# Earlier input and first-normalisation schedule with double-buffered Q/K weights, zero-filled input tiles, exact-width V matmuls and a reordered vector loop

A Trainium2 kernel in raw Bass, reviewed for correctness before it was run.

## The reference

~~~python
import numpy as np
import jax
import jax.numpy as jnp
def _softmax(x, axis=-1):
    return jax.nn.softmax(x, axis=axis)
def _gelu(x):
    return jax.nn.gelu(x, approximate=True)
def _silu(x):
    return jax.nn.silu(x)
def _sigmoid(x):
    return jax.nn.sigmoid(x)
def _layernorm(x, axis=-1, eps=1e-05):
    m = jnp.mean(x, axis=axis, keepdims=True)
    v = jnp.var(x, axis=axis, keepdims=True)
    return (x - m) / jnp.sqrt(v + eps)
def _scatter_add(tgt, idx, src, axis=0):
    return tgt.at[idx].add(src)
def _segment_sum(src, seg, n):
    return jax.ops.segment_sum(src, seg, n)
kernel_name = 'mk_conv_preact_d2_conv_nhwc384_r4_37ca4e'
def setup_inputs(seed: int=0):
    np.random.seed(seed)
    _w = jnp.asarray
    def _rec_inputs():
        import jax
        import jax.numpy as jnp
        _gk = jax.random.key(seed)
        x = -0.0001476 + 0.9999 * jax.random.normal(jax.random.fold_in(_gk, 1), (32, 56, 56, 96), jnp.float32)
        return x
    x = _rec_inputs()
    def _L0_conv_setup():
        import jax, jax.numpy as jnp
        import numpy as np
        WIN = 7
        SHIFT = 3
        HEADS = 12
        L = WIN * WIN
        def _relative_position_index():
            coords = np.stack(np.meshgrid(np.arange(WIN), np.arange(WIN), indexing='ij'))
            flat = coords.reshape(2, -1)
            rel = flat[:, :, None] - flat[:, None, :]
            rel = rel.transpose(1, 2, 0).astype(np.int64)
            rel[..., 0] += WIN - 1
            rel[..., 1] += WIN - 1
            rel[..., 0] *= 2 * WIN - 1
            return rel.sum(-1).reshape(-1)
        def _shift_mask(H, W):
            img = np.zeros((H, W), dtype=np.float32)
            slices = [(0, -WIN), (-WIN, -SHIFT), (-SHIFT, None)]
            cnt = 0
            for hs in slices:
                for ws in slices:
                    img[hs[0]:hs[1], ws[0]:ws[1]] = cnt
                    cnt += 1
            nH, nW = (H // WIN, W // WIN)
            mw = img.reshape(nH, WIN, nW, WIN).transpose(0, 2, 1, 3).reshape(nH * nW, L)
            diff = mw[:, :, None] - mw[:, None, :]
            return np.where(diff != 0, -100.0, 0.0).astype(np.float32)
        key = jax.random.key(seed)
        ks = jax.random.split(key, 6)
        C = 96
        return {'x': jax.random.normal(ks[0], (32, 56, 56, C), dtype=jnp.float32), 'qkv_w': jax.random.normal(ks[1], (3 * C, C), dtype=jnp.float32) * 0.02, 'qkv_b': jax.random.normal(ks[2], (3 * C,), dtype=jnp.float32) * 0.02, 'proj_w': jax.random.normal(ks[3], (C, C), dtype=jnp.float32) * 0.02, 'proj_b': jax.random.normal(ks[4], (C,), dtype=jnp.float32) * 0.02, 'rel_table': jax.random.normal(ks[5], ((2 * WIN - 1) ** 2, HEADS), dtype=jnp.float32) * 0.02}
    _L0_conv_all = _L0_conv_setup()
    _L0_conv_in = {k: v for k, v in _L0_conv_all.items() if k in ('qkv_w', 'qkv_b', 'proj_w', 'proj_b', 'rel_table')}
    del _L0_conv_all
    def _L1_conv_setup():
        import jax, jax.numpy as jnp
        import numpy as np
        WINDOW = (1, 5, 20)
        FILL = 1.0
        def box_sum(x, axis, w):
            if w == 1:
                return x
            lo = w // 2
            hi = w - lo - 1
            xm = jnp.moveaxis(x, axis, -1)
            shp = xm.shape
            xr = xm.reshape(-1, 1, shp[-1])
            k = jnp.ones((1, 1, w), x.dtype)
            y = jax.lax.conv_general_dilated(xr, k, window_strides=(1,), padding=[(lo, hi)])
            return jnp.moveaxis(y.reshape(shp), -1, axis)
        key = jax.random.key(seed)
        x = jax.random.normal(key, (2, 64, 64, 96), dtype=jnp.float32)
        return {'x': x}
    _L1_conv_all = _L1_conv_setup()
    _L1_conv_in = {k: v for k, v in _L1_conv_all.items() if k in ()}
    del _L1_conv_all
    return {'x': x, 'L0_conv_qkv_w': _L0_conv_in['qkv_w'], 'L0_conv_qkv_b': _L0_conv_in['qkv_b'], 'L0_conv_proj_w': _L0_conv_in['proj_w'], 'L0_conv_proj_b': _L0_conv_in['proj_b'], 'L0_conv_rel_table': _L0_conv_in['rel_table']}
def reference(x, L0_conv_qkv_w, L0_conv_qkv_b, L0_conv_proj_w, L0_conv_proj_b, L0_conv_rel_table):
    import jax
    import jax.numpy as jnp
    def _L0_conv_ref(x, qkv_w, qkv_b, proj_w, proj_b, rel_table):
        import jax, jax.numpy as jnp
        import numpy as np
        WIN = 7
        SHIFT = 3
        HEADS = 12
        L = WIN * WIN
        def _relative_position_index():
            coords = np.stack(np.meshgrid(np.arange(WIN), np.arange(WIN), indexing='ij'))
            flat = coords.reshape(2, -1)
            rel = flat[:, :, None] - flat[:, None, :]
            rel = rel.transpose(1, 2, 0).astype(np.int64)
            rel[..., 0] += WIN - 1
            rel[..., 1] += WIN - 1
            rel[..., 0] *= 2 * WIN - 1
            return rel.sum(-1).reshape(-1)
        def _shift_mask(H, W):
            img = np.zeros((H, W), dtype=np.float32)
            slices = [(0, -WIN), (-WIN, -SHIFT), (-SHIFT, None)]
            cnt = 0
            for hs in slices:
                for ws in slices:
                    img[hs[0]:hs[1], ws[0]:ws[1]] = cnt
                    cnt += 1
            nH, nW = (H // WIN, W // WIN)
            mw = img.reshape(nH, WIN, nW, WIN).transpose(0, 2, 1, 3).reshape(nH * nW, L)
            diff = mw[:, :, None] - mw[:, None, :]
            return np.where(diff != 0, -100.0, 0.0).astype(np.float32)
        N, H, W, C = x.shape
        d = C // HEADS
        nH, nW = (H // WIN, W // WIN)
        num_win = nH * nW
        idx = _relative_position_index()
        bias = rel_table[idx].reshape(L, L, HEADS).transpose(2, 0, 1)
        xs = jnp.roll(x, shift=(-SHIFT, -SHIFT), axis=(1, 2))
        xw = xs.reshape(N, nH, WIN, nW, WIN, C).transpose(0, 1, 3, 2, 4, 5)
        xw = xw.reshape(N * num_win, L, C)
        qkv = xw @ qkv_w.T + qkv_b
        qkv = qkv.reshape(N * num_win, L, 3, HEADS, d).transpose(2, 0, 3, 1, 4)
        q, k, v = (qkv[0], qkv[1], qkv[2])
        q = q * d ** (-0.5)
        attn = jnp.einsum('bhqd,bhkd->bhqk', q, k) + bias[None]
        mask = jnp.asarray(_shift_mask(H, W))
        attn = attn.reshape(N, num_win, HEADS, L, L) + mask[None, :, None]
        attn = attn.reshape(N * num_win, HEADS, L, L)
        attn = jax.nn.softmax(attn, axis=-1)
        out = jnp.einsum('bhqk,bhkd->bhqd', attn, v)
        out = out.transpose(0, 2, 1, 3).reshape(N * num_win, L, C)
        out = out @ proj_w.T + proj_b
        out = out.reshape(N, nH, nW, WIN, WIN, C).transpose(0, 1, 3, 2, 4, 5)
        out = out.reshape(N, H, W, C)
        out = jnp.roll(out, shift=(SHIFT, SHIFT), axis=(1, 2))
        return out
    def _L1_conv_ref(x):
        import jax, jax.numpy as jnp
        import numpy as np
        WINDOW = (1, 5, 20)
        FILL = 1.0
        def box_sum(x, axis, w):
            if w == 1:
                return x
            lo = w // 2
            hi = w - lo - 1
            xm = jnp.moveaxis(x, axis, -1)
            shp = xm.shape
            xr = xm.reshape(-1, 1, shp[-1])
            k = jnp.ones((1, 1, w), x.dtype)
            y = jax.lax.conv_general_dilated(xr, k, window_strides=(1,), padding=[(lo, hi)])
            return jnp.moveaxis(y.reshape(shp), -1, axis)
        w0, w1, w2 = WINDOW
        s = box_sum(box_sum(x, 1, w0), 2, w1)
        num = box_sum(s * s, 3, w2)
        d = box_sum(box_sum(box_sum(x * x, 1, w0), 2, w1), 3, w2)
        c0 = box_sum(jnp.ones((x.shape[1],), x.dtype), 0, w0)
        c1 = box_sum(jnp.ones((x.shape[2],), x.dtype), 0, w1)
        norm = c0[:, None] * c1[None, :]
        denum = d * norm[None, :, :, None]
        return jnp.nan_to_num(num / denum, nan=FILL)
    def _gn(v, G=32, eps=1e-05):
        B_, H_, W_, C_ = v.shape
        g = v.reshape(B_, H_, W_, G, C_ // G)
        m = jnp.mean(g, axis=(1, 2, 4), keepdims=True)
        s = jnp.var(g, axis=(1, 2, 4), keepdims=True)
        return ((g - m) / jnp.sqrt(s + eps)).reshape(v.shape)
    def _ln_c(v, eps=1e-06):
        m = jnp.mean(v, axis=-1, keepdims=True)
        s = jnp.var(v, axis=-1, keepdims=True)
        return (v - m) / jnp.sqrt(s + eps)
    def _ln_t(v, eps=1e-05):
        m = jnp.mean(v, axis=-1, keepdims=True)
        s = jnp.var(v, axis=-1, keepdims=True)
        return (v - m) / jnp.sqrt(s + eps)
    def _to_tokens(v):
        B_, H_, W_, C_ = v.shape
        return v.reshape(B_, H_ * W_, C_)
    def _from_tokens(t, like):
        return t.reshape(like.shape)
    x = x + _L0_conv_ref(_gn(x), L0_conv_qkv_w, L0_conv_qkv_b, L0_conv_proj_w, L0_conv_proj_b, L0_conv_rel_table)
    x = x + _L1_conv_ref(_gn(x))
    return x
_drawn_inputs = setup_inputs
def setup_inputs(seed=0):
    import zlib
    import numpy as np
    out = dict(_drawn_inputs(seed))
    spreads = {}
    factors = {'L0_conv_qkv_w': 8.0,
     'L0_conv_qkv_b': 8.0,
     'L0_conv_proj_w': 7.848,
     'L0_conv_proj_b': 2.868,
     'L0_conv_rel_table': 8.0}
    for name, (base, spread) in spreads.items():
        noise = np.random.default_rng([zlib.crc32(name.encode()), seed]).standard_normal(out[name].shape)
        drawn = base * np.exp(spread * noise) if base else spread * noise
        out[name] = jnp.asarray(drawn.astype(out[name].dtype))
    for name, factor in factors.items():
        out[name] = (out[name] * factor).astype(out[name].dtype)
    return out
~~~

## The kernel before

This version passed the check below.

Parts that the change does not touch are left out, as marked.

~~~python
from contextlib import ExitStack
import numpy as np
import concourse.bass as bass
from concourse import mybir
F32 = mybir.dt.float32
BF16 = mybir.dt.bfloat16
ALU = mybir.AluOpType
ACT = mybir.ActivationFunctionType
AX = mybir.AxisListType
IMAGES, SIDE, C = 32, 56, 96
WIN, SHIFT, HEADS = 7, 3, 12
L = WIN * WIN
D = C // HEADS
UNITS = SIDE // WIN
PAIRS = SIDE // WIN // 2
STEPS = UNITS * PAIRS
TOK = UNITS * L
HQ = 4
HG = HEADS // HQ
HP = HEADS // 2
HALF = HEADS // 2 * L
SC = HEADS * L
VC = 2 * (D + 1)
GRP = 3
EPS = 1e-5
TINY = 1e-36
ROWS2 = 2 * SIDE
TILES = 4
PW = SIDE + 4
GROUPS = SIDE // (2 * TILES)
GTOK = TILES * ROWS2
ALL_UNITS = IMAGES * UNITS
ALL_STEPS = IMAGES * STEPS
ALL_GROUPS = IMAGES * GROUPS
LOADS = UNITS
LOAD_AT, FILL_AT, STATS_AT, HIGH_AT, LOW_AT = -78, -50, -49, -27, -27
QK_AT, V_AT, O_AT, TURN_O_AT, PROJ_AT, X1_AT, X1_STATS_AT = -15, 0, 6, 7, 8, 9, 11
STAGE_AT = -10
QK_AHEAD, X_AHEAD = (1 - QK_AT) // 4, (2 - FILL_AT) // 4
Y_AT, PAIR_AT, FOUR_AT, BOX_AT = 45, 46, 47, 48
SQ_AT, DEEP_AT, WIDE_AT, RATIO_AT, OUT_AT, STORE_AT = 49, 50, 51, 52, 53, 54
NORM1 = dict(aggr=-21, mean=-20, dev=-20, var=-19, root=-19, scale=-18, weights=-16, high=-16, fold=-15)
NORM2 = dict(aggr=39, mean=40, dev=40, var=41, root=41, scale=42)
FIRST_SLOT, END_SLOT = LOAD_AT, STEPS * (IMAGES - 1) + 4 * GROUPS + STORE_AT
K_ID, K_ROLL, K_BAND, K_GRP = 0, 128, 240, 336
K_MASK = 432
K_HALF = K_MASK + 4 * L
K_WIDE = K_HALF + 2
QN = 64 + L
K_PICK = K_WIDE + ROWS2
K_N = K_PICK + QN
def shape_constants():
    k = np.zeros((128, K_N), np.float32)
    k[:, K_ID:K_ID + 128] = np.eye(128)
    for j in range(2 * SIDE):
        k[j // SIDE * SIDE + (j % SIDE + SHIFT) % SIDE, K_ROLL + j] = 1
    for c in range(C):
# ... lines 58 to 68 left out
    for last_row in range(2):
        for last_col in range(2):
            for w in range(2):
# ... lines 72 to 74 left out
                if last_col and w == 1:
                    cut |= region[1][:, None] != region[1][None, :]
                at = K_MASK + (2 * last_row + last_col) * L
                k[64 * w:64 * w + L, at:at + L] = np.where(cut, -100.0, 0.0)
    for h in range(2):
        k[64 * h:64 * h + L, K_HALF + h] = 1
    return k
def units(s, at):
    k = s - at
    return [k // 4] if k % 4 == 0 and 0 <= k // 4 < ALL_UNITS else []
def images(s, at):
    k = s - at
    return [k // STEPS] if k % STEPS == 0 and 0 <= k // STEPS < IMAGES else []
def group_of(k):
    m, v = divmod(k - DEEP_AT // 4, UNITS)
    return GROUPS * m + v if 0 <= m < IMAGES and v < GROUPS else None
def groups(s, at):
    k = s - at
    if k % 4:
        return []
    g = group_of(k // 4 + DEEP_AT // 4)
    return [] if g is None else [g]
def steps(j):
    return [j] if 0 <= j < ALL_STEPS else []
def build(nc, x, wT, bias_row, pT, pb_row, flipped, consts, out):
    ctx = ExitStack()
    with ctx:
        def sb(name, shape, dt=F32):
            return ctx.enter_context(nc.sbuf_tensor(name, shape, dt))
        def psum(name, shape):
            return ctx.enter_context(nc.psum_tensor(name, shape, F32))
        def signal(name):
            return ctx.enter_context(nc.semaphore(name))
        K = sb("K", [128, K_N])
        ident = K[:, K_ID:K_ID + 128]
        roll = K[:, K_ROLL:K_ROLL + 2 * SIDE]
        band = K[0:C, K_BAND:K_BAND + C]
        group = K[0:C, K_GRP:K_GRP + C]
        half_of = K[:, K_HALF:K_HALF + 2]
        pick = K[0:QN, K_PICK:K_PICK + QN]
        wide_count = K[0:ROWS2, K_WIDE:K_WIDE + ROWS2]
        WT = sb("WT", [C + 1, 3 * C])
        DG = sb("DG", [C + 1, C + 1])
        WH = sb("WH", [C + 1, 2 * C], BF16)
        WL = sb("WL", [C + 1, 2 * C], BF16)
        WHV = [sb(f"WHV{i}", [C + 1, C], BF16) for i in range(2)]
        WLV = [sb(f"WLV{i}", [C + 1, C], BF16) for i in range(2)]
        PT = sb("PT", [C + 1, C])
        table = [sb(f"table{i}", [128, SC]) for i in range(4)]
        tok_in = [sb(f"tok_in{i}", [2 * SIDE, 4, C]) for i in range(LOADS)]
        X = [sb(f"X{i}", [C, UNITS * TOK]) for i in range(2)]
        XH = sb("XH", [C + 1, UNITS * TOK + 16], BF16)
        XL = sb("XL", [C + 1, UNITS * TOK + 16], BF16)
        qn = [[sb(f"qn{p}{i}", [C, 2 * TOK], BF16) for i in range(2)] for p in "hl"]
        kn = [[sb(f"kn{p}{i}", [C, 2 * TOK], BF16) for i in range(2)] for p in "hl"]
        QS = [sb(f"QS{i}", [128, HG, 2 * TOK + 16], BF16) for i in range(2)]
        KS = sb("KS", [128, HG, 2 * TOK], BF16)
        KE = [sb(f"KE{i}", [128, HEADS, 2 * TOK], BF16) for i in range(2)]
        V = [sb(f"V{i}", [128, UNITS, HP, 2, D + 1]) for i in range(2)]
        T = [sb(f"T{i}", [128, HEADS, 64]) for i in range(4)]
        MX = [sb(f"MX{i}", [128, HEADS]) for i in range(4)]
        P32 = [sb(f"P32{i}", [128, HEADS, L]) for i in range(3)]
        bias_raw = P32[0][:, :, :].rearrange("p h k -> p (h k)").rearrange("p (k h) -> p k h", h=HEADS)
        rden = sb("rden", [128, PAIRS * HEADS])
        O = [sb(f"O{i}", [128, PAIRS, C]) for i in range(2)]
        OT = sb("OT", [C + 1, TOK])
        X1 = [sb(f"X1{i}", [C, SIDE * SIDE + 8]) for i in range(2)]
        Y = sb("Y", [C, 2 * TILES, PW])
# ... lines 143 to 146 left out
        SQ = sb("SQ", [C, GTOK])
# ... lines 148 to 203 left out
        PE_LINKS, ACT_LINKS = (3, 2), (14, 11)
# ... lines 205 to 238 left out
        def _(sp):
            def load(U):
                m, u = divmod(U, UNITS)
                if U >= LOADS:
                    sp.wait_ge(xT_made, U - LOADS + 1)
                for h2, (t, n, row) in unit_runs(u):
                    src = x[m][row:row + 2 * n - 1:2, :, :].rearrange("t w c -> w t c")
                    sp.dma_start(tok_in[U % LOADS][SIDE * h2:SIDE * h2 + SIDE, t:t + n, :], src
                                 ).then_inc(loaded[U % LOADS], 16)
            def stage(S):
                b = S % 2
                sp.wait_ge(kl_made, 2 * S + 2)
                if S:
                    sp.wait_ge(staged, 16 * (3 * HG + HQ) * S)
                for r, part in enumerate((0, 0, 1)):
                    for gq in range(HG):
                        sp.dma_start(KS[r:128:4, gq, :], kn[part][b][32 * gq:32 * gq + 32, :]
                                     ).then_inc(k_stacked, 16)
                sp.wait_ge(ql_made, 2 * S + 2)
                if S >= 2:
                    sp.wait_ge(scores_made, 2 * PAIRS * (S - 1))
                for r, part in enumerate((0, 1, 0)):
                    for gq in range(HG):
                        sp.dma_start(QS[b][r:128:4, gq, 0:2 * TOK], qn[part][b][32 * gq:32 * gq + 32, :]
                                     ).then_inc(staged, 16)
                sp.wait_ge(k_stacked, 16 * 3 * HG * (S + 1))
                for i in range(HQ):
                    rows = slice(32 * i, 32 * i + 32)
                    sp.dma_start(KE[b][rows, i::HQ, :], KS[rows, :, :]).then_inc(staged, 16)
            def store(G):
                m, v = divmod(G, GROUPS)
                sp.wait_ge(out_made, G + 1)
                for h2, (t, n, row) in store_runs(v):
                    dst = out[m][row:row + 2 * n - 1:2, :, :].rearrange("t w c -> w t c")
                    sp.dma_start(dst, tok_out[G % 2][SIDE * h2:SIDE * h2 + SIDE, t:t + n, :]
                                 ).then_inc(stored[G % 2], 16)
            sp.dma_start(K[:, :], consts).then_inc(consts_in, 16)
            for U in range(UNITS):
                load(U)
            sp.dma_start(WT[0:C, :], wT).then_inc(consts_in, 16)
            sp.dma_start(WT[C:C + 1, :], bias_row).then_inc(consts_in, 16)
            sp.dma_start(PT[0:C, :], pT).then_inc(consts_in, 16)
            sp.dma_start(PT[C:C + 1, :], pb_row).then_inc(consts_in, 16)
            for i in range(2):
                sp.dma_start(tok_out[i][0:1, 0, :], pb_row).then_inc(stored[i], 16)
            sp.wait_ge(pool_fills, 1)
            for q in range(L):
                i, j = q // WIN, q % WIN
                src = flipped[WIN - 1 - i:2 * WIN - 1 - i, WIN - 1 - j:2 * WIN - 1 - j, :]
                sp.dma_start(bias_raw[q:q + 65:64, :, :].rearrange("p (i j) h -> p i (j h)", i=WIN),
                             src.rearrange("(o i) j h -> o i (j h)", o=1).broadcast_to([2, WIN, WIN * HEADS])
                             ).then_inc(bias_in, 16)
            sp.wait_ge(dve_fills, len(scores_operands))
            for s in range(FIRST_SLOT, END_SLOT + 1):
                for U in units(s, LOAD_AT):
                    if U >= UNITS:
                        load(U)
                for U in units(s, STAGE_AT - 4):
                    if U % 2:
                        stage(U // 2)
                for G in groups(s, STORE_AT):
                    store(G)
            for i in range(2):
                sp.wait_ge(stored[i], stores_before(ALL_GROUPS + (ALL_GROUPS - i) % 2))
        @block.tensor
        def _(pe):
            def turn_x(U):
                pe.wait_ge(loaded[U % LOADS], loads_before(U))
                k = U - X_AHEAD
                if k >= 0:
                    pe.wait_ge(v_kept, 2 * (k + 1))
                elif U:
                    pe.wait_ge(x_kept, U)
                for t in range(4):
                    n = 2 * SIDE if t < 3 else SIDE
                    mm = pe.transpose(bankA[0:C, 2 * SIDE * t:2 * SIDE * t + n], tok_in[U % LOADS][0:n, t, :],
                                      roll[0:n, 0:n])
                mm.then_inc(xT_made, 1)
            def project(dst, col, u, done):
                xs = slice(TOK * u, TOK * u + TOK)
                pe.matmul(dst[0:C, 0:TOK], WH[:, col:col + C], XH[:, xs], start=True, stop=False)
                pe.matmul(dst[0:C, 0:TOK], WH[:, col:col + C], XL[:, xs], start=False, stop=False)
                pe.matmul(dst[0:C, 0:TOK], WL[:, col:col + C], XH[:, xs], start=False, stop=True
                          ).then_inc(done, 1)
            def qk(U):
                m, u = divmod(U, UNITS)
                if u == 0:
                    pe.wait_ge(folded, 2 * m + 1)
                pe.wait_ge(xl_made, U + 1)
                if U >= QK_AHEAD + 2:
                    pe.wait_ge(x1_made, U - QK_AHEAD - 1)
                elif U:
                    pe.wait_ge(ql_made, U)
                project(bankB, 0, u, q_made)
                G = group_of(U - QK_AHEAD - 1)
                if G is not None:
                    pe.wait_ge(out_made, G + 1)
                elif U:
                    pe.wait_ge(kl_made, U)
                project(bankC, C, u, k_made)
            def values(U):
                m, u = divmod(U, UNITS)
                if u == 0:
                    pe.wait_ge(folded, 2 * m + 2)
                pe.wait_ge(xl_made, min(U + 2, ALL_UNITS) if u < UNITS - 1 else U + 1)
                if U >= 2:
                    pe.wait_ge(o_kept, U - 1)
                else:
                    pe.wait_ge(x_kept, U + X_AHEAD)
                for w in range(2):
                    for p in range(PAIRS):
                        at = TOK * u + L * (2 * p + w)
                        xh, xl = XH[:, at:at + 64], XL[:, at:at + 64]
                        col = (2 * p + w) * C // 2
                        for part, (lhs, rhs) in enumerate(((xh, WHV), (xh, WLV), (xl, WHV))):
                            for h in range(2):
                                wv = rhs[m % 2][:, :].rearrange("c (a h d) -> c a h d", h=2, d=D)
                                mm = pe.matmul(bankA[64 * h:64 * h + 64, col:col + C // 2], lhs, wv[:, :, h, :],
                                               start=(part == 0), stop=(part == 2))
                mm.then_inc(v_made, 1)
            def scores(j):
                U, p = divmod(j, PAIRS)
                u = U % UNITS
                if j % (2 * PAIRS) == 0:
                    pe.wait_ge(staged, 16 * (3 * HG + HQ) * (U // 2 + 1))
                if j:
                    pe.wait_ge(biased, j)
                Q, E = QS[u // 2 % 2], KE[u // 2 % 2]
                for w in range(2):
                    at = TOK * (u % 2) + L * (2 * p + w)
                    for gq, h0, h1 in ((0, 0, 4), (1, 4, 6), (1, 6, 8), (2, 8, 12)):
                        bank, col = divmod(h0 * L, HALF)
                        mm = pe.matmul(pS[64 * w:64 * w + 64, bank, col:col + (h1 - h0) * L],
                                       Q[:, gq, at:at + 64], E[:, h0:h1, at:at + L], start=True, stop=True)
                mm.then_inc(scores_made, 1)
            def turn_scores(j):
                pe.wait_ge(shifted, j + 1)
                if j:
                    pe.wait_ge(p_made, j)
                for h in range(HP):
                    c, at = divmod(h, HP // 2)
                    mm = pe.transpose(pP[:, c, QN * at:QN * at + QN], T[j % 4][0:QN, 2 * h:2 * h + 2, :], pick)
                mm.then_inc(turned, 1)
            def times_v(j):
                U, p = divmod(j, PAIRS)
# ... lines 384 to 388 left out
                for h in range(HP):
                    col = VC * (HP * p + h)
                    for w in range(2):
                        mm = pe.matmul(pO[64 * w:64 * w + L, col:col + VC], P32[j % 3][:, 2 * h + w, :],
                                       V[U % 2][:, 2 * p + w, h, :, :], start=True, stop=True)
                mm.then_inc(pv_made, 1)
            def turn_o(U):
                pe.wait_ge(o_made, U + 1)
# ... lines 397 to 402 left out
                for p in range(PAIRS):
                    mm = pe.transpose(bankA[0:C, QN * p:QN * p + QN], O[U % 2][0:QN, p, :], pick)
                mm.then_inc(oT_made, 1)
            def project_o(U):
                pe.wait_ge(o_kept, U + 1)
                G = group_of(U + 1)
                if G is not None:
                    pe.wait_ge(ratio_made, G + 1)
                elif U + 1 + QK_AHEAD < ALL_UNITS:
                    pe.wait_ge(ql_made, U + 2 + QK_AHEAD)
                pe.matmul(bankB[0:C, 0:TOK], PT[:, :], OT[:, :], start=True, stop=True).then_inc(proj_made, 1)
            def norm_mean(m, which):
                pe.wait_ge(norm_aggr[which], m + 1)
                wait_for_values(m, which, "mean")
                pe.matmul(bankA[0:C, 0:1], group, mv[which][:, 0:1], start=True, stop=True
                          ).then_inc(norm_pe[which], 1)
# ... lines 419 to 422 left out
            def norm_weights(m):
                pe.wait_ge(norm_act[0], ACT_LINKS[0] * m + 12)
                wait_for_values(m, 0, "weights")
                pe.matmul(bankA[0:C + 1, 0:3 * C], DG[:, :], WT[:, :], start=True, stop=True
                          ).then_inc(norm_pe[0], 1)
# ... lines 428 to 430 left out
            def wait_for_statistics(s):
# ... lines 432 to 435 left out
                for m in images(s - 2, NORM1["weights"]):
                    pe.wait_ge(folded, 2 * m + 2)
            def deep_squares(G):
                k = STEPS * (G // GROUPS) // 4 + G % GROUPS + DEEP_AT // 4
# ... lines 440 to 446 left out
                for t in range(TILES):
                    mm = pe.matmul(bankB[0:ROWS2, C * t:C * t + C], SQ[:, ROWS2 * t:ROWS2 * t + ROWS2], band,
                                   start=True, stop=True)
                mm.then_inc(csq_made, 1)
            def wide_squares(G):
                pe.wait_ge(csq_kept, G + 1)
                pe.matmul(bankB[0:ROWS2, 0:TILES * C], wide_count, csq[:, :], start=True, stop=True
                          ).then_inc(den_made, 1)
            def deep_y(G):
# ... lines 456 to 461 left out
                for t in range(TILES):
                    mm = pe.matmul(bankC[0:ROWS2, C * t:C * t + C], ybox2[:, ROWS2 * t:ROWS2 * t + ROWS2], band,
                                   start=True, stop=True)
                mm.then_inc(num_made, 1)
            def turn_x1(G):
                m, v = divmod(G, GROUPS)
                pe.wait_ge(numt_made, G + 1)
                for t in range(TILES):
                    at = ROWS2 * (TILES * v + t)
                    mm = pe.transpose(bankC[0:ROWS2, C * t:C * t + C], X1[m % 2][0:C, at:at + ROWS2],
                                      ident[0:C, 0:C])
                mm.then_inc(x1T_made, 1)
            pe.wait_ge(consts_in, 16 * 5)
            pe.wait_ge(dve_fills, len(scores_operands) + 1)
# ... lines 476 to 508 left out
        def _(act):
            act.preload_act_table_set("natural_log_exp_and_others")
            def keep_x(U):
# ... lines 512 to 515 left out
                src = bankA[0:C, 0:TOK].rearrange("c (i w j) -> c i w j", i=WIN, w=UNITS)
                act.activation(win_order(X[m % 2][:, TOK * u:TOK * u + TOK]), src, ACT.Copy).then_inc(x_kept, 1)
            def high_qk(U):
                b, s = U // 2 % 2, slice(TOK * (U % 2), TOK * (U % 2) + TOK)
                act.wait_ge(q_made, U + 1)
                if U >= 4:
                    act.wait_ge(staged, 16 * (3 * HG + HQ) * (U // 2 - 1))
                act.activation(qn[0][b][:, s], bankB[0:C, 0:TOK], ACT.Copy).then_inc(qh_made, 1)
                act.wait_ge(k_made, U + 1)
                act.activation(kn[0][b][:, s], bankC[0:C, 0:TOK], ACT.Copy).then_inc(kh_made, 1)
            def keep_v(U):
                act.wait_ge(v_made, U + 1)
# ... lines 528 to 541 left out
            def keep_o(U):
# ... lines 543 to 545 left out
                src = bankA[0:C, 0:PAIRS * QN].rearrange("c (a q) -> c a q", q=QN)[:, :, 0:2 * L]
                act.activation(OT[0:C, :].rearrange("c (a q) -> c a q", q=2 * L), src, ACT.Copy
                               ).then_inc(o_kept, 1)
            def norm_link(m, which, k, ins):
                ins.then_inc(norm_act[which], 1)
                act.wait_ge(norm_act[which], ACT_LINKS[which] * m + k)
            def norm_deviation(m, which):
                gw = g[which]
                act.wait_ge(norm_pe[which], PE_LINKS[which] * m + 1)
                norm_link(m, which, 1, act.activation(gw[:, MINUS_MEAN:MINUS_MEAN + 1], bankA[0:C, 0:1], ACT.Copy,
                                                      scale=-1.0))
                norm_link(m, which, 2, act.activation(gw[:, DEV:DEV + 1], bankA[0:C, 0:1], ACT.Identity,
                                                      scale=-1.0, bias=mv[which][:, 0:1]))
                norm_link(m, which, 3, act.activation(gw[:, V2:V2 + 1], gw[:, DEV:DEV + 1], ACT.Identity,
                                                      scale=gw[:, DEV:DEV + 1], bias=mv[which][:, 1:2]))
            def norm_root(m, which):
                gw = g[which]
                act.wait_ge(norm_pe[which], PE_LINKS[which] * m + 2)
                norm_link(m, which, 4, act.activation(gw[:, VE:VE + 1], bankA[0:C, 0:1], ACT.Identity,
                                                      bias=epsilon[:, 0:1]))
                norm_link(m, which, 5, act.activation(gw[:, LN:LN + 1], bankA[0:C, 0:1], ACT.Ln,
                                                      bias=epsilon[:, 0:1]))
            def norm_scale(m, which):
                gw = g[which]
                def col(i):
                    return gw[:, i:i + 1]
                norm_link(m, which, 6, act.activation(col(R0), col(LN), ACT.Exp, scale=-0.5))
                norm_link(m, which, 7, act.activation(col(SQR), col(R0), ACT.Square))
                norm_link(m, which, 8, act.activation(col(SQV), col(SQR), ACT.Identity, scale=col(VE)))
                norm_link(m, which, 9, act.activation(col(NW), col(SQV), ACT.Identity, scale=-0.5,
                                                      bias=one_half[:, 0:1]))
                if which and m:
                    act.wait_ge(sq_made, GROUPS * m)
                norm_link(m, which, 10, act.activation(col(RS), col(R0), ACT.Identity, scale=col(NW)))
                if which:
                    norm_link(m, 1, 11, act.activation(col(NB), col(MINUS_MEAN), ACT.Identity, scale=col(RS)))
                else:
                    norm_link(m, 0, 11, act.activation(DG[0:C, C:C + 1], col(MINUS_MEAN), ACT.Identity,
                                                       scale=col(RS)))
                    norm_link(m, 0, 12, act.activation(DG[0:C, 0:C], ident[0:C, 0:C], ACT.Identity, scale=col(RS)))
            def high_weights(m):
                act.wait_ge(norm_pe[0], PE_LINKS[0] * m + 3)
                if m:
                    act.wait_ge(k_made, UNITS * m)
                norm_link(m, 0, 13, act.activation(WH[:, :], bankA[0:C + 1, 0:2 * C], ACT.Copy))
                if m >= 2:
                    act.wait_ge(v_made, UNITS * (m - 1))
                norm_link(m, 0, 14, act.activation(WHV[m % 2][:, :], bankA[0:C + 1, 2 * C:3 * C], ACT.Copy))
            def normalise(G):
                m, v = divmod(G, GROUPS)
                x1 = X1[m % 2][:, GTOK * v:GTOK * v + GTOK].rearrange("c (r w) -> c r w", w=SIDE)
                if v == 0:
                    act.wait_ge(wrapped, (UNITS + 1) * (m + 1))
                if G:
                    act.wait_ge(ybox_step, 3 * G)
                act.activation(Y[:, :, 2:2 + SIDE], x1, ACT.Identity,
                               bias=g[1][:, NB:NB + 1], scale=g[1][:, RS:RS + 1]).then_inc(y_made, 1)
            def square(G):
                m, v = divmod(G, GROUPS)
                if G:
                    act.wait_ge(csq_made, G)
                act.activation(SQ[:, :], X1[m % 2][:, GTOK * v:GTOK * v + GTOK], ACT.Square,
                               bias=g[1][:, NB:NB + 1], scale=g[1][:, RS:RS + 1]).then_inc(sq_made, 1)
            def square_box(G):
                act.wait_ge(ybox_step, 3 * G + 3)
# ... lines 611 to 613 left out
            def keep_squares(G):
                act.wait_ge(csq_made, G + 1)
                if G:
                    act.wait_ge(den_made, G)
                act.activation(csq[:, :], bankB[0:ROWS2, 0:TILES * C], ACT.Copy).then_inc(csq_kept, 1)
            def invert(G):
                act.wait_ge(den_made, G + 1)
                if G:
                    act.wait_ge(numt_made, G)
                act.activation(rd[:, :], bankB[0:ROWS2, 0:TILES * C], ACT.Ln, bias=tiny[0:ROWS2, 0:1]
                               ).then_inc(ln_made, 1)
                act.wait_ge(ln_made, G + 1)
                act.activation(rd[:, :], rd[:, :], ACT.Exp, scale=-1.0).then_inc(rd_made, 1)
            act.wait_ge(ones_ended, 1)
            act.wait_ge(dve_setup, 3)
# ... lines 629 to 659 left out
        def _(dve):
# ... lines 661 to 679 left out
            def low_k(U):
                b, s = U // 2 % 2, slice(TOK * (U % 2), TOK * (U % 2) + TOK)
                dve.wait_ge(kh_made, U + 1)
                dve.tensor_tensor(kn[1][b][:, s], bankC[0:C, 0:TOK], kn[0][b][:, s], ALU.subtract
                                  ).then_inc(kl_made, 1)
            got = pO[:, 0:PAIRS * HP * VC].rearrange("p (a d) -> p a d", d=D + 1)
# ... lines 686 to 697 left out
            def add_residual(U):
                m, u = divmod(U, UNITS)
                dve.wait_ge(proj_made, U + 1)
                if m >= 2:
                    dve.wait_ge(x1T_made, GROUPS * (m - 2) + min(u, GROUPS - 1) + 1)
                dst = X1[m % 2][0:C, TOK * u + SHIFT:TOK * u + SHIFT + TOK].rearrange("c (i w j) -> c i w j", i=WIN, j=WIN)
                src = bankB[0:C, 0:TOK].rearrange("c (w i j) -> c i w j", w=UNITS, i=WIN)
                dve.tensor_tensor(dst, src, win_order(X[m % 2][:, TOK * u:TOK * u + TOK]), ALU.add
                                  ).then_inc(x1_made, 1)
            def stats_of_x1(U):
                m, u = divmod(U, UNITS)
                dve.wait_ge(x1_made, U + 1)
                dve.bn_stats(stats[1][:, u, :], X1[m % 2][0:C, TOK * u + SHIFT:TOK * u + SHIFT + TOK]
                             ).then_inc(x1_stats, 1)
            def stats_of_x(U):
                m, u = divmod(U, UNITS)
                dve.wait_ge(x_kept, U + 1)
                dve.bn_stats(stats[0][:, u, :], X[m % 2][:, TOK * u:TOK * u + TOK]).then_inc(x_stats, 1)
            def norm_mean(m, which):
                dve.wait_ge((x_stats, x1_stats)[which], UNITS * (m + 1))
                if m:
                    dve.wait_ge(norm_act[which], ACT_LINKS[which] * m)
                dve.bn_aggr(mv[which][:, :], stats[which][:, :, :].rearrange("c u s -> c (u s)")
                            ).then_inc(norm_aggr[which], 1)
            def fold(m):
                dve.wait_ge(norm_act[0], ACT_LINKS[0] * m + 14)
                dve.tensor_tensor(WL[:, :], bankA[0:C + 1, 0:2 * C], WH[:, :], ALU.subtract).then_inc(folded, 1)
                dve.tensor_tensor(WLV[m % 2][:, :], bankA[0:C + 1, 2 * C:3 * C], WHV[m % 2][:, :], ALU.subtract
                                  ).then_inc(folded, 1)
            def scale_squares(G):
                dve.wait_ge(rd_made, G + 1)
                dve.scalar_tensor_tensor(out=bankB[0:ROWS2, 0:TILES * C], in0=bankB[0:ROWS2, 0:TILES * C], scalar=TINY,
                                         in1=rd[:, :], op0=ALU.add, op1=ALU.mult).then_inc(dent_made, 1)
            def scale_boxes(G):
                dve.wait_ge(num_made, G + 1)
                if G:
                    dve.wait_ge(out_made, G)
                dve.scalar_tensor_tensor(out=numt[:, :], in0=bankC[0:ROWS2, 0:TILES * C], scalar=TINY,
                                         in1=rd[:, :], op0=ALU.add, op1=ALU.mult).then_inc(numt_made, 1)
            def ratio(G):
                dve.wait_ge(dent_made, G + 1)
                dve.wait_ge(numt_made, G + 1)
                dve.scalar_tensor_tensor(out=numt[:, :], in0=bankB[0:ROWS2, 0:TILES * C], scalar=-2.0, in1=numt[:, :],
                                         op0=ALU.add, op1=ALU.mult).then_inc(ratio_made, 1)
            def result(G):
                dve.wait_ge(x1T_made, G + 1)
                dve.wait_ge(ratio_made, G + 1)
                dve.wait_ge(stored[G % 2], stores_before(G))
                dve.tensor_tensor(tok_out[G % 2][:, :, :].rearrange("p t c -> p (t c)"),
                                  bankC[0:ROWS2, 0:TILES * C], numt[:, :], ALU.subtract).then_inc(out_made, 1)
            def setup_link(k, ins):
                ins.then_inc(dve_setup, 1)
# ... lines 750 to 765 left out
            dve.memset(epsilon[:, :], EPS).then_inc(dve_setup, 1)
            dve.memset(one_half[:, :], 1.5).then_inc(dve_setup, 1)
            setup_link(4, dve.tensor_scalar(WT[:, 0:C], WT[:, 0:C], float(D) ** -0.5, None, ALU.mult))
            for b in range(2):
                setup_link(5 + b, dve.tensor_copy(
                    V[b][:, :, :, :, D].rearrange("p w a h -> p (w a) h"),
                    half_of.unsqueeze(1).broadcast_to([128, UNITS * HP, 2])))
            setup_link(7, dve.tensor_copy(DG[C:C + 1, :], K[C:C + 1, K_ID:K_ID + C + 1]))
            for s in range(FIRST_SLOT, END_SLOT + 1):
                if s == -2:
                    make_tables()
                for m in images(s, NORM1["fold"]):
                    fold(m)
                for j in steps(s + 1):
                    add_bias(j)
                for U in units(s, X1_AT):
                    add_residual(U)
                for U in units(s, QK_AT + 1):
                    low_k(U)
                for U in units(s, STATS_AT):
                    stats_of_x(U)
                for j in steps(s + 1):
                    maximum(j)
                for G in groups(s, RATIO_AT):
                    scale_squares(G)
                    scale_boxes(G)
                    ratio(G)
                for G in groups(s, OUT_AT):
                    result(G)
                for U in units(s, QK_AT):
                    low_q(U)
                for U in units(s, O_AT):
                    invert_sums(U)
                    divide_o(U)
                for U in units(s, X1_AT):
                    if U % UNITS == UNITS - 1:
                        stats_of_x1(U)
                for U in units(s, X1_STATS_AT):
                    if U % UNITS < UNITS - 1:
                        stats_of_x1(U)
                for m in images(s, NORM1["aggr"]):
                    norm_mean(m, 0)
                for m in images(s, NORM2["aggr"]):
                    norm_mean(m, 1)
        @block.gpsimd
        def _(pool):
            def high_x(U):
# ... lines 813 to 815 left out
                if m:
                    pool.wait_ge(v_made, U - UNITS + 1)
                pool.tensor_copy(XH[0:C, s], X[m % 2][:, s]).then_inc(xh_made, 1)
            def low_x(U):
                m, u = divmod(U, UNITS)
                s = slice(TOK * u, TOK * u + TOK)
                pool.wait_ge(xh_made, U + 1)
                pool.tensor_tensor(XL[0:C, s], X[m % 2][:, s], XH[0:C, s], ALU.subtract).then_inc(xl_made, 1)
            def pairs_of_y(G):
                pool.wait_ge(y_made, G + 1)
# ... lines 826 to 837 left out
            def wrap(U):
# ... lines 839 to 842 left out
                if U:
                    pool.wait_ge(wrapped, (UNITS + 1) * m + u)
                n = WIN if u < UNITS - 1 else WIN - 1
                pool.tensor_copy(of_row[:, WIN * u:WIN * u + n, 0:SHIFT], after[:, WIN * u:WIN * u + n, 0:SHIFT]
                                 ).then_inc(wrapped, 1)
                if n < WIN:
                    end = SIDE * SIDE
                    pool.wait_ge(wrapped, (UNITS + 1) * m + UNITS)
                    pool.tensor_copy(X1[m % 2][0:C, end - SIDE:end - SIDE + SHIFT], X1[m % 2][0:C, end:end + SHIFT]
                                     ).then_inc(wrapped, 1)
            def shift(j):
                pool.wait_ge(maxed, j + 1)
                t = T[j % 4][:, :, 0:L]
                pool.tensor_tensor(t, t, MX[j % 4][:, :].unsqueeze(2).broadcast_to([128, HEADS, L]),
                                   ALU.subtract).then_inc(shifted, 1)
            zero = [P32[0], XL, V[0], V[1], T[0], T[1], T[2], T[3], O[0], O[1], Y]
            one = [XH, OT]
            for t in zero:
                pool.memset(t[tuple([slice(None)] * len(t.shape))], 0.0).then_inc(pool_fills, 1)
            for t in one:
                pool.memset(t[tuple([slice(None)] * len(t.shape))], 1.0).then_inc(pool_fills, 1)
            pool.wait_ge(pool_fills, len(zero) + len(one))
            pool.memset(XH[0:C, UNITS * TOK:], 0.0).then_inc(ones_ended, 1)
            for s in range(FIRST_SLOT, END_SLOT + 1):
                for G in groups(s, BOX_AT):
                    box(G)
                for j in steps(s + 1):
                    shift(j)
                for G in groups(s, PAIR_AT):
                    pairs_of_y(G)
                for G in groups(s, FOUR_AT):
                    fours_of_y(G)
                for U in units(s, HIGH_AT):
                    high_x(U)
                for U in units(s, LOW_AT):
                    low_x(U)
                for U in units(s, X1_STATS_AT + 1):
# ... lines 880 to 884 left out
def kernel(x, L0_conv_qkv_w, L0_conv_qkv_b, L0_conv_proj_w, L0_conv_proj_b, L0_conv_rel_table):
# ... lines 886 to 896 left out
    }
    nc = bacc.Bacc("TRN2", target_bir_lowering=False, num_devices=1)
    args = [nc.dram_tensor(k, a.shape, mybir.dt.from_np(a.dtype), kind="ExternalInput").ap()
            for k, a in arrays.items()]
    out = nc.dram_tensor("out", (IMAGES, SIDE, SIDE, C), F32, kind="ExternalOutput").ap()
# ... lines 902 to 905 left out
~~~

## The change

The change starts loading, transposing and normalising each image four slots earlier, so that the folded projection weights are ready before the first Q/K projection needs them. `WH` and `WL` become double-buffered because the new weights now arrive while the previous image is still being projected. Input tiles are zeroed once so that every input transpose has the same full shape, and the V projection computes only the 49 real tokens of a window. On the vector engine the ratio and result work moves ahead of the row maximum, which frees banks B and C sooner.

~~~diff
--- before.py
+++ after.py
@@ -32,15 +32,15 @@
 ALL_UNITS = IMAGES * UNITS
 ALL_STEPS = IMAGES * STEPS
 ALL_GROUPS = IMAGES * GROUPS
 LOADS = UNITS
-LOAD_AT, FILL_AT, STATS_AT, HIGH_AT, LOW_AT = -78, -50, -49, -27, -27
+LOAD_AT, FILL_AT, STATS_AT, HIGH_AT, LOW_AT = -82, -54, -53, -27, -27
 QK_AT, V_AT, O_AT, TURN_O_AT, PROJ_AT, X1_AT, X1_STATS_AT = -15, 0, 6, 7, 8, 9, 11
 STAGE_AT = -10
 QK_AHEAD, X_AHEAD = (1 - QK_AT) // 4, (2 - FILL_AT) // 4
 Y_AT, PAIR_AT, FOUR_AT, BOX_AT = 45, 46, 47, 48
 SQ_AT, DEEP_AT, WIDE_AT, RATIO_AT, OUT_AT, STORE_AT = 49, 50, 51, 52, 53, 54
-NORM1 = dict(aggr=-21, mean=-20, dev=-20, var=-19, root=-19, scale=-18, weights=-16, high=-16, fold=-15)
+NORM1 = dict(aggr=-25, mean=-24, dev=-24, var=-23, root=-23, scale=-22, weights=-20, high=-20, fold=-19)
 NORM2 = dict(aggr=39, mean=40, dev=40, var=41, root=41, scale=42)
 FIRST_SLOT, END_SLOT = LOAD_AT, STEPS * (IMAGES - 1) + 4 * GROUPS + STORE_AT
 K_ID, K_ROLL, K_BAND, K_GRP = 0, 128, 240, 336
 K_MASK = 432
@@ -114,10 +114,10 @@
         pick = K[0:QN, K_PICK:K_PICK + QN]
         wide_count = K[0:ROWS2, K_WIDE:K_WIDE + ROWS2]
         WT = sb("WT", [C + 1, 3 * C])
         DG = sb("DG", [C + 1, C + 1])
-        WH = sb("WH", [C + 1, 2 * C], BF16)
-        WL = sb("WL", [C + 1, 2 * C], BF16)
+        WH = [sb(f"WH{i}", [C + 1, 2 * C], BF16) for i in range(2)]
+        WL = [sb(f"WL{i}", [C + 1, 2 * C], BF16) for i in range(2)]
         WHV = [sb(f"WHV{i}", [C + 1, C], BF16) for i in range(2)]
         WLV = [sb(f"WLV{i}", [C + 1, C], BF16) for i in range(2)]
         PT = sb("PT", [C + 1, C])
         table = [sb(f"table{i}", [128, SC]) for i in range(4)]
@@ -272,17 +272,18 @@
                     dst = out[m][row:row + 2 * n - 1:2, :, :].rearrange("t w c -> w t c")
                     sp.dma_start(dst, tok_out[G % 2][SIDE * h2:SIDE * h2 + SIDE, t:t + n, :]
                                  ).then_inc(stored[G % 2], 16)
             sp.dma_start(K[:, :], consts).then_inc(consts_in, 16)
+            sp.wait_ge(pool_fills, LOADS)
             for U in range(UNITS):
                 load(U)
             sp.dma_start(WT[0:C, :], wT).then_inc(consts_in, 16)
             sp.dma_start(WT[C:C + 1, :], bias_row).then_inc(consts_in, 16)
             sp.dma_start(PT[0:C, :], pT).then_inc(consts_in, 16)
             sp.dma_start(PT[C:C + 1, :], pb_row).then_inc(consts_in, 16)
             for i in range(2):
                 sp.dma_start(tok_out[i][0:1, 0, :], pb_row).then_inc(stored[i], 16)
-            sp.wait_ge(pool_fills, 1)
+            sp.wait_ge(pool_fills, LOADS + 1)
             for q in range(L):
                 i, j = q // WIN, q % WIN
                 src = flipped[WIN - 1 - i:2 * WIN - 1 - i, WIN - 1 - j:2 * WIN - 1 - j, :]
                 sp.dma_start(bias_raw[q:q + 65:64, :, :].rearrange("p (i j) h -> p i (j h)", i=WIN),
@@ -309,17 +310,16 @@
                     pe.wait_ge(v_kept, 2 * (k + 1))
                 elif U:
                     pe.wait_ge(x_kept, U)
                 for t in range(4):
-                    n = 2 * SIDE if t < 3 else SIDE
-                    mm = pe.transpose(bankA[0:C, 2 * SIDE * t:2 * SIDE * t + n], tok_in[U % LOADS][0:n, t, :],
-                                      roll[0:n, 0:n])
+                    at = 2 * SIDE * t
+                    mm = pe.transpose(bankA[0:C, at:at + 2 * SIDE], tok_in[U % LOADS][:, t, :], roll[0:2 * SIDE, :])
                 mm.then_inc(xT_made, 1)
-            def project(dst, col, u, done):
+            def project(dst, col, m, u, done):
                 xs = slice(TOK * u, TOK * u + TOK)
-                pe.matmul(dst[0:C, 0:TOK], WH[:, col:col + C], XH[:, xs], start=True, stop=False)
-                pe.matmul(dst[0:C, 0:TOK], WH[:, col:col + C], XL[:, xs], start=False, stop=False)
-                pe.matmul(dst[0:C, 0:TOK], WL[:, col:col + C], XH[:, xs], start=False, stop=True
+                pe.matmul(dst[0:C, 0:TOK], WH[m % 2][:, col:col + C], XH[:, xs], start=True, stop=False)
+                pe.matmul(dst[0:C, 0:TOK], WH[m % 2][:, col:col + C], XL[:, xs], start=False, stop=False)
+                pe.matmul(dst[0:C, 0:TOK], WL[m % 2][:, col:col + C], XH[:, xs], start=False, stop=True
                           ).then_inc(done, 1)
             def qk(U):
                 m, u = divmod(U, UNITS)
                 if u == 0:
@@ -328,15 +328,15 @@
                 if U >= QK_AHEAD + 2:
                     pe.wait_ge(x1_made, U - QK_AHEAD - 1)
                 elif U:
                     pe.wait_ge(ql_made, U)
-                project(bankB, 0, u, q_made)
+                project(bankB, 0, m, u, q_made)
                 G = group_of(U - QK_AHEAD - 1)
                 if G is not None:
                     pe.wait_ge(out_made, G + 1)
                 elif U:
                     pe.wait_ge(kl_made, U)
-                project(bankC, C, u, k_made)
+                project(bankC, C, m, u, k_made)
             def values(U):
                 m, u = divmod(U, UNITS)
                 if u == 0:
                     pe.wait_ge(folded, 2 * m + 2)
@@ -347,14 +347,14 @@
                     pe.wait_ge(x_kept, U + X_AHEAD)
                 for w in range(2):
                     for p in range(PAIRS):
                         at = TOK * u + L * (2 * p + w)
-                        xh, xl = XH[:, at:at + 64], XL[:, at:at + 64]
+                        xh, xl = XH[:, at:at + L], XL[:, at:at + L]
                         col = (2 * p + w) * C // 2
                         for part, (lhs, rhs) in enumerate(((xh, WHV), (xh, WLV), (xl, WHV))):
                             for h in range(2):
                                 wv = rhs[m % 2][:, :].rearrange("c (a h d) -> c a h d", h=2, d=D)
-                                mm = pe.matmul(bankA[64 * h:64 * h + 64, col:col + C // 2], lhs, wv[:, :, h, :],
+                                mm = pe.matmul(bankA[64 * h:64 * h + L, col:col + C // 2], lhs, wv[:, :, h, :],
                                                start=(part == 0), stop=(part == 2))
                 mm.then_inc(v_made, 1)
             def scores(j):
                 U, p = divmod(j, PAIRS)
@@ -584,11 +584,11 @@
                                                        scale=col(RS)))
                     norm_link(m, 0, 12, act.activation(DG[0:C, 0:C], ident[0:C, 0:C], ACT.Identity, scale=col(RS)))
             def high_weights(m):
                 act.wait_ge(norm_pe[0], PE_LINKS[0] * m + 3)
-                if m:
-                    act.wait_ge(k_made, UNITS * m)
-                norm_link(m, 0, 13, act.activation(WH[:, :], bankA[0:C + 1, 0:2 * C], ACT.Copy))
+                if m >= 2:
+                    act.wait_ge(k_made, UNITS * (m - 1))
+                norm_link(m, 0, 13, act.activation(WH[m % 2][:, :], bankA[0:C + 1, 0:2 * C], ACT.Copy))
                 if m >= 2:
                     act.wait_ge(v_made, UNITS * (m - 1))
                 norm_link(m, 0, 14, act.activation(WHV[m % 2][:, :], bankA[0:C + 1, 2 * C:3 * C], ACT.Copy))
             def normalise(G):
@@ -720,9 +720,9 @@
                 dve.bn_aggr(mv[which][:, :], stats[which][:, :, :].rearrange("c u s -> c (u s)")
                             ).then_inc(norm_aggr[which], 1)
             def fold(m):
                 dve.wait_ge(norm_act[0], ACT_LINKS[0] * m + 14)
-                dve.tensor_tensor(WL[:, :], bankA[0:C + 1, 0:2 * C], WH[:, :], ALU.subtract).then_inc(folded, 1)
+                dve.tensor_tensor(WL[m % 2][:, :], bankA[0:C + 1, 0:2 * C], WH[m % 2][:, :], ALU.subtract).then_inc(folded, 1)
                 dve.tensor_tensor(WLV[m % 2][:, :], bankA[0:C + 1, 2 * C:3 * C], WHV[m % 2][:, :], ALU.subtract
                                   ).then_inc(folded, 1)
             def scale_squares(G):
                 dve.wait_ge(rd_made, G + 1)
@@ -777,22 +777,22 @@
                 for m in images(s, NORM1["fold"]):
                     fold(m)
                 for j in steps(s + 1):
                     add_bias(j)
+                for G in groups(s, RATIO_AT):
+                    scale_squares(G)
+                    scale_boxes(G)
+                    ratio(G)
                 for U in units(s, X1_AT):
                     add_residual(U)
+                for G in groups(s, OUT_AT):
+                    result(G)
                 for U in units(s, QK_AT + 1):
                     low_k(U)
                 for U in units(s, STATS_AT):
                     stats_of_x(U)
                 for j in steps(s + 1):
                     maximum(j)
-                for G in groups(s, RATIO_AT):
-                    scale_squares(G)
-                    scale_boxes(G)
-                    ratio(G)
-                for G in groups(s, OUT_AT):
-                    result(G)
                 for U in units(s, QK_AT):
                     low_q(U)
                 for U in units(s, O_AT):
                     invert_sums(U)
@@ -854,9 +854,9 @@
                 pool.wait_ge(maxed, j + 1)
                 t = T[j % 4][:, :, 0:L]
                 pool.tensor_tensor(t, t, MX[j % 4][:, :].unsqueeze(2).broadcast_to([128, HEADS, L]),
                                    ALU.subtract).then_inc(shifted, 1)
-            zero = [P32[0], XL, V[0], V[1], T[0], T[1], T[2], T[3], O[0], O[1], Y]
+            zero = [*tok_in, P32[0], XL, V[0], V[1], T[0], T[1], T[2], T[3], O[0], O[1], Y]
             one = [XH, OT]
             for t in zero:
                 pool.memset(t[tuple([slice(None)] * len(t.shape))], 0.0).then_inc(pool_fills, 1)
             for t in one:
~~~

## The check

The check is the build for the chip, then a run in the instruction-level simulator with its race detector on. The run must end, and the outputs must be finite and agree with the reference within bounds. The ways it can end:

A. it passes
B. a data race: two accesses to the same memory (SBUF, PSUM or DRAM) that nothing orders, a PSUM bank conflict among them
C. a semaphore race: a wait that different increments can meet, or an increment or clear that is not ordered with a wait and can change what the wait sees
D. deadlock or hang: instructions wait on each other for ever, whether the build finds the cycle, the simulator stops, or the run times out
E. NaN or inf turns up in an output or on the way
F. wrong values: finite, but they differ from the reference by more than the check allows
G. a read of memory that was never written or still holds another tile's data, or an access out of bounds
H. the build refuses the kernel: no space, an operand or instruction that the hardware rules do not allow, or a check of the builder such as low-precision accumulation
I. the chip stops the program with an error

## The review, before the run

**Bank A and the two normalisations (highest risk).** `bankA` serves `turn_x`, `values`, `turn_o` and both group norms. `STEPS` is 8·4 = 32, and `images(s, at)` fires at s = 32m + at.

- Before: NORM1 `mean` at 32m−20 is 12 mod 32, and NORM2 `mean` at 32m+40 is 8 mod 32. The two chains were four slots apart.
- After: NORM1 `mean` at 32m−24 is 8 mod 32. For m = 2 this is slot 40, exactly where NORM2 of image 0 starts.
- The rest coincides too: aggr −25+64 = 39, var −23+64 = 41, scale −22+64 = 42. The overlap recurs for every later pair (m, m−2).

Both chains use the same PSUM words. PE `norm_mean(m, which)` writes `bankA[0:C, 0:1]` for either `which`, and ACT `norm_deviation` reads `bankA[0:C, 0:1]` twice.

In slot 40 PE therefore issues `norm_mean(2, 0)` and `norm_mean(0, 1)`. The second waits only for its own `norm_aggr[which]` and, through `wait_for_values`, apparently for `v_kept`. Nothing visible makes it wait for `norm_act` of the other chain, which would show that ACT has read the first mean. DVE's `norm_mean` waits only on `norm_act[which]` of its own chain, so `norm_aggr` carries no ordering either.

The PE write can thus land during or before ACT's read. That is an unordered write and read of one bank. The Trainium skill's PSUM page says two engines in the same bank and quadrant collide even at different addresses. The variance matmuls in slot 41 share the bank in the same way. `wait_for_statistics` appears to act two slots after `weights`, ahead of `turn_x`, so it does not separate two means in one slot. Images 0 and 1 run NORM1 alone at slots −24 and 8, so start-up would look clean.

**Other bank A users.** `FILL_AT` = −54 gives `X_AHEAD` = 14. `turn_x(U)` at 4U−54 waits for `values(U−14)` at 4U−56, the correct predecessor. For U < 2, `values(U)` waits for `x_kept` U+14, that is `keep_x(U+13)` at 4U−2. Weights at 32m−20 and fold at 32m−19 still precede `turn_x` in the next slot.

**X reuse.** `keep_x(U)` at 4U−54 overwrites what `add_residual(U−16)` reads at 4U−55. The order is tight but right. The guarding wait is in omitted lines and did not change.

**WH/WL.** Image m overwrites the buffer of image m−2, and `k_made >= UNITS*(m-1)` covers all its projections, with q before k. `fold` follows through `norm_act` 14m+14. `qk` waits for `folded` 2m+1. Safe.

**Input tiles.** Rows 56–111 of t = 3 are never loaded, so there the wider transpose reads the new zero fill. SP waits for `pool_fills` 8 before any load and 9 before `bias_raw`, matching the order in `zero`. Columns end at 336+112 = 448, inside one 512-word bank, and `keep_x` reads only 392. A hidden fixed-count wait on `pool_fills` would be a small risk.

**V width.** V pad rows must stay zero because the padded score columns exponentiate to 1, so `keep_v` must already copy only 49 rows per half. The two `v_kept` increments per unit agree. The wait for `xl_made` U+2 is now merely stricter than needed.

**DVE reorder.** In slots 0 mod 4, `ratio` now precedes `maximum(s+1)`. In slots 1 mod 4, `result` does. Their inputs come from PE and ACT work in earlier slots. `O_AT` = 6 and the four T buffers imply that PE and ACT consume maxima from an earlier slot, so no cycle appears. `numt` and `rd` keep `out_made` and `numt_made`.

**Numerics.** No formula changed. If the race resolves badly, one norm takes the other's mean, which would also give wrong values.

Least trusted: the new NORM1 slots set against NORM2 on `bankA[0:C, 0:1]`.

Chances: A 6%, B 83%, C 2%, D 3%, E 1%, F 3%, G 1%, H 1%, I 0%.

Forecast: B

## The result

The version failed with a data race.

~~~text
PsumBankConflict: PSUM bank conflict (core 0): Activation READ(pM0) and the earlier PE WRITE(pM0) both use PSUM bank 5, partitions 0-31, and nothing orders them: the earlier instruction is PE instruction #1793 and engine Activation is only synchronized with PE instructions through #1792. Two engines may not access one 2048-byte PSUM bank within the same 32-partition quadrant at the same time, reads included and whether or not their bytes overlap (here partitions 0-95 on PE and 0-95 on Activation): the bank is one single-ported RAM per partition and the hardware does not arbitrate. On trn2 the NEFF runs to completion and NRT reports TRAINIUM_NC_ERROR_TYPE_PSUM_COLLISION (NRT_EXEC_COMPLETED_WITH_ERR, code 1004), a colliding read can return corrupted data and a colliding Activation or DVE write is mostly dropped; measured for every pairing of a PE write, an Activation read or write and a DVE read or write in one block, clean across quadrants and across banks. Order the two with a semaphore wait, or put them on different banks. (neuron-cc's scheduler fences such pairs, in a pass concourse does not run; Tile serializes the accesses to each PSUM bank.)
Prior Instruction I-7270 :  PE Matmult wait:S[v_kept]>=22 out=[dt.float32@pM0_set:[[512, 96], [1, 1]]] in=[dt.float32@mv1_set:[[2, 96], [1, 1]], dt.float32@K_set+336:[[855, 96], [1, 96]]] start_tensor_calc=True stop_tensor_calc=True tile_size=(128, 128) tile_position=(0, 0)  update:S[norm2_pe]++1
Current Instruction I-60632 : ACT Activation wait:S[norm1_pe]>=7 out=[dt.float32@g0_set+10:[[14, 96], [1, 1]]] in=[dt.float32@pM0_set:[[512, 96], [1, 1]], 0, -1, 0] func=ActivationFunctionType.Copy  update:S[norm1_act]++1
~~~

## The repair

A later version passed the same check. Against the failing version:

~~~diff
--- before.py
+++ after.py
@@ -31,22 +31,22 @@
 GTOK = TILES * ROWS2
 ALL_UNITS = IMAGES * UNITS
 ALL_STEPS = IMAGES * STEPS
 ALL_GROUPS = IMAGES * GROUPS
 LOADS = UNITS
 LOAD_AT, FILL_AT, STATS_AT, HIGH_AT, LOW_AT = -82, -54, -53, -27, -27
 QK_AT, V_AT, O_AT, TURN_O_AT, PROJ_AT, X1_AT, X1_STATS_AT = -15, 0, 6, 7, 8, 9, 11
 STAGE_AT = -10
 QK_AHEAD, X_AHEAD = (1 - QK_AT) // 4, (2 - FILL_AT) // 4
-Y_AT, PAIR_AT, FOUR_AT, BOX_AT = 45, 46, 47, 48
-SQ_AT, DEEP_AT, WIDE_AT, RATIO_AT, OUT_AT, STORE_AT = 49, 50, 51, 52, 53, 54
+Y_AT, PAIR_AT, FOUR_AT, BOX_AT = 53, 54, 55, 56
+SQ_AT, DEEP_AT, WIDE_AT, RATIO_AT, OUT_AT, STORE_AT = 57, 58, 59, 60, 61, 62
 NORM1 = dict(aggr=-25, mean=-24, dev=-24, var=-23, root=-23, scale=-22, weights=-20, high=-20, fold=-19)
-NORM2 = dict(aggr=39, mean=40, dev=40, var=41, root=41, scale=42)
+NORM2 = dict(aggr=39, mean=48, dev=48, var=49, root=49, scale=50)
 FIRST_SLOT, END_SLOT = LOAD_AT, STEPS * (IMAGES - 1) + 4 * GROUPS + STORE_AT
 K_ID, K_ROLL, K_BAND, K_GRP = 0, 128, 240, 336
 K_MASK = 432
 K_HALF = K_MASK + 4 * L
 K_WIDE = K_HALF + 2
 QN = 64 + L
 K_PICK = K_WIDE + ROWS2
 K_N = K_PICK + QN
 def shape_constants():
~~~

## Why

**The two constants.** The fault comes from two schedule lines read together: the new `NORM1 = dict(aggr=-25, mean=-24, dev=-24, ...)` and the unchanged `NORM2 = dict(aggr=39, mean=40, dev=40, ...)`. `images(s, at)` fires at s = 32m + at. For m = 2 the first norm's mean falls in slot 64 − 24 = 40, and the second norm's mean for m = 0 also falls in slot 40. In the version before, the first norm's mean for m = 2 fell in slot 64 − 20 = 44, after the second norm's slots 40 to 42.

Both chains use the same PSUM words. `norm_mean` on PE writes `bankA[0:C, 0:1]` for either `which`, and `norm_deviation` on ACT reads it.

**The message, counted out.**
- The ACT instruction waits for `norm1_pe` >= 7. In `norm_deviation` the wait is `PE_LINKS[which] * m + 1`, so 3·2 + 1 = 7 gives m = 2, `which` = 0. It is the `ACT.Copy` that reads the mean.
- The PE matmul reads `mv1_set` and `K_set+336` (`group`), and increments `norm2_pe`. That is `norm_mean` with `which` = 1.
- Its wait is `v_kept` >= 22. With two increments per unit this covers units 0 to 10, and unit 10 runs in slot 40, so m = 0.

PE therefore writes the mean of image 2's first norm and then, as #1793, the mean of image 0's second norm into the same column. ACT's wait is met by the seventh `norm1_pe` increment, so it knows PE only through #1792. That number fits `norm_mean(2, 0)`, though the instruction itself is not printed.

In the other direction, #1793 waits for `norm_aggr` and `v_kept`. DVE's `norm_mean` waits for its own chain's statistics and, when m > 0, for `norm_act` of its own chain; for image 0 it has no `norm_act` wait at all. Nothing tells PE that ACT has read the first mean.

**The repair.** `NORM2 = dict(aggr=39, mean=48, dev=48, var=49, root=49, scale=50)` removes the conflict. Modulo 32 the second norm now uses slots 16 to 18 (mean to scale), while the first uses 8 to 13 (mean to fold). For the pair above, the first norm ends with `fold` in slot 45.

`wait_for_statistics` has `images(s - 2, NORM1["weights"])` with `pe.wait_ge(folded, 2 * m + 2)`, which for m = 2 falls in slot 46. If it is called in every slot (its call is in lines left out), PE cannot reach slot 48 before DVE has folded. `fold` itself waits for all fourteen `norm_act[0]` links of that image, so every first-norm read of the bank is finished by then. This is a cure by real waits, not a silenced check.

The move of `Y_AT` through `STORE_AT` by 8 follows from it. `normalise` and `square` read `g[1]`, which `norm_scale` writes in slot 50. `Y_AT` left at 45 would place `normalise` ahead of it in ACT's program. A shift of 8 keeps every residue modulo 4.

The double-buffered `WH` and `WL`, the zeroed `tok_in`, the full-height transposes, the `L`-wide V matmuls and the DVE reorder are all kept in the passing version. So are the earlier `LOAD_AT`, `FILL_AT` and `NORM1`. None of them needed repair.

**Not settled.** The run stopped at the first conflict. Whether the variance matmuls in slot 41 would have been reported too, and whether a smaller shift or an extra wait across the two chains would do, was not run.

## On a chip

Yes: the Trainium skill's PSUM page reports that a TensorE write overlapping a ScalarE read in one bank and quadrant raises `PSUM_COLLISION` (status 1004) and can return wrong data, and the tool message says the same. Because both matmuls write the same column, the code also allows ACT to take the other norm's mean with no overlap in time. Neither outcome was run on a chip.

## The review in hindsight

The review forecast B and named the pair the tool reported. The deciding step was reducing the slots to numbers: "For m = 2 this is slot 40, exactly where NORM2 of image 0 starts." It then checked the visible waits that might separate the two chains and found none that shows ACT's read of the first mean.

It marked the hidden wait as a guess: "through `wait_for_values`, apparently for `v_kept`". The message confirms this with `v_kept` >= 22, and it also confirms that this wait does not cover ACT's read of the first mean.

It predicted that start-up would look clean, since images 0 and 1 run the first norm alone. That agrees with a report at m = 2. The buffers and loops it called safe are unchanged in the version that passed. One slip does not alter the finding: DVE's `norm_mean` also waits for its statistics, and for image 0 it has no `norm_act` wait.

## What to carry to other kernels

When a stage of a software-pipelined schedule is moved, reduce every stage that shares a PSUM bank to its slot modulo the period, and look for coincidences between different trips, such as image m against image m−2. For each pair on the bank, first of all those that meet, find a wait by which the later writer learns that the earlier value was read. Spacing in slots orders nothing by itself, though waits that lie between the stages may depend on it, and a stage moved to restore it may have to carry its consumers along.
